# A change to a kernel

A Trainium2 kernel in raw Bass for eight cores. Each change is traced through the code before it is run; then its result is given, and at the end why.

## The inputs

From the reference program:

~~~python
kernel_name = 'mk_prb_d1_jaxref_2048_a9c745'
~~~

The reference program's inputs, by name, type and shape, before any split over the cores:

~~~text
L0_attn_x: float32 [2, 8192, 2048]
L0_attn_Wq: float32 [2048, 2048]
L0_attn_bq: float32 [2048]
L0_attn_Wk: float32 [2048, 512]
L0_attn_bk: float32 [512]
L0_attn_Wv: float32 [2048, 512]
L0_attn_bv: float32 [512]
L0_attn_Wo: float32 [2048, 2048]
L0_attn_bo: float32 [2048]
L0_ffn_wq_gate: int32 [5632, 2048]
L0_ffn_s_gate: float32 [5632]
L0_ffn_wq_up: int32 [5632, 2048]
L0_ffn_s_up: float32 [5632]
L0_ffn_wq_down: int32 [2048, 5632]
L0_ffn_s_down: float32 [2048]
~~~

## The kernel

This version passes the check below. Parts that the changes do not touch are left out, as marked.

~~~python
import collections
import contextlib
import math
import numpy as np
import concourse.bass as bass
import concourse.mybir as mybir
from concourse.bass_utils import run_bass_kernel_spmd
F32 = mybir.dt.float32
BF16 = mybir.dt.bfloat16
U8 = mybir.dt.uint8
AF = mybir.ActivationFunctionType
ALU = mybir.AluOpType
AX = mybir.AxisListType
T = 8192
D = 2048
OWN = 2048
NCH = 16
NHT = 44
NSLOT = 5
EXPS = 1.0 / math.sqrt(128.0)
LN_EPS = 1e-5
UNITS = [(s, h) for s in range(4) for h in range(16)]
PAIRS = [(u, p) for u, (s, _) in enumerate(UNITS) for p in range(8 * (s + 1))]
PAIR_NO = {up: i for i, up in enumerate(PAIRS)}
RING = [(s, g, j) for s in range(4) for g in range(4) for j in range(s + 1)]
RING_NO = {c: n for n, c in enumerate(RING)}
JOB_MM = {"T": 8, "K": 16, "V": 16, "KN": 4, "CK": 1, "Q": 16, "QN": 4, "CQ": 1, "AT": 4, "WO": 16}
# ... lines 28 to 43 stand in the diff
            big = [x for pair in zip(vs, qs) for x in pair] + qs[4:] + ks
            for t, (_, inside) in zip(nxt, vs + ks):
                inside.append((7, t))
# ... lines 47 to 53 left out
        else:
            big = [x for pair in zip(vs, ks) for x in pair]
# ... lines 56 to 75 left out
def schedule():
    bg = collections.deque((job, collections.deque(inside)) for job, inside in job_order())
    cost = {job: JOB_COST[job[0]] / JOB_MM[job[0]] for job, _ in bg}
    seq = []
    at = [0]
    pending = collections.deque()
    done = set()
    def small(job):
        seq.append(("J", job, 0, JOB_MM[job[0]]))
        done.add(job)
        return JOB_COST[job[0]]
    def step_job(n, i):
        job, inside = bg[0]
# ... lines 89 to 93 left out
        m0 = at[0]
        m1 = min(16, m0 + max(1, n), inside[0][0] if inside else 16)
        seq.append(("J", job, m0, m1))
        at[0] = m1
# ... lines 98 to 103 left out
        while job not in done:
# ... lines 105 to 107 left out
        for n, (job, inside) in enumerate(bg):
# ... lines 109 to 113 left out
    def blocked(units_done):
        if not bg:
# ... lines 116 to 123 stand in the diff
    marker = {0: ("Q", 1, 6), 1: ("Q", 2, 6), 2: ("Q", 3, 6), 3: ("WO", 15, 2)}
# ... lines 125 to 154 left out
    for o in range(16):
        seq.append(("J", ("WO", o, 3), 0, 16))
    return seq
# ... lines 158 to 169 stand in the diff
        _open = _m1 < 16
    if _m0 == 0:
        if JOB_MM[_job[0]] == 16:
            _b = _bank
        elif _open:
            _b = 1 - _bank
        else:
            _b = _bank = 1 - _bank
        JOB_NO[_job] = len(JOB_NO)
        JOB_BANK[_job] = (_b, len(BANK_JOBS[_b]))
        BANK_JOBS[_b].append(_job)
SEQ_END = {it[1]: x for x, it in enumerate(SEQ) if it[0] == "J" and it[3] == JOB_MM[it[1][0]]}
SEQ_AV = {it[1]: x for x, it in enumerate(SEQ) if it[0] == "AV"}
WO_LIST = [j for j in JOB_NO if j[0] == "WO"]
WO_NO = {j: n for n, j in enumerate(WO_LIST)}
ROPE_LIST = [j for j in sorted(SEQ_END, key=SEQ_END.get) if j[0] in ("K", "Q")]
ROPE_NO = {j: n for n, j in enumerate(ROPE_LIST)}
WOW_NO = {(o, 0): o for o in range(16)}
WOW_NO.update({(o, 1): 16 + o for o in range(16)})
def wow_buf(k):
# ... lines 190 to 196 stand in the diff
def seq_columns():
    total, at = 0, []
    for it in SEQ:
# ... lines 200 to 202 left out
        elif it[0] == "AV":
            total += 1032
        elif it[0] == "J":
# ... lines 206 to 220 stand in the diff
    took = {"T": 0.7, "V": 0.7, "KN": 1.0, "CK": 0.3, "QN": 0.8, "CQ": 0.3, "AT": 0.55, "WO": 0.8,
            "K": 0.1}
    begins = [c / 2300.0 for c in SEQ_COLS]
# ... lines 224 to 245 left out
    order = []
# ... lines 247 to 250 left out
        item, us, earliest = c[2].pop(0)
# ... lines 252 to 255 left out
    for x, it in enumerate(SEQ):
# ... lines 257 to 260 left out
        if us:
            while chains:
# ... lines 263 to 265 left out
                    break
# ... lines 267 to 278 stand in the diff
            x1 = starts[("T", a + 1, 0)]
            chains.append([begins[x1] - 0.5, x1, [(("ST", a + 2, k), 0.62 if k < 3 else 1.0, 0.0)
                                                  for k in range(4)]])
        elif kind in ("K", "Q"):
            x1 = rope_until[x]
            chains.append([begins[x1] - 0.3, x1, [(("RO", it[1], k), t, ends[x] + 1.2)
                                                  for k, t in enumerate((0.7, 0.7, 0.7, 0.8, 0.5))]])
    for c in list(chains):
        while c in chains:
# ... lines 288 to 293 stand in the diff
    x_own = nc.dram_tensor("x_ownT", [16, 128, OWN], F32, kind="ExternalInput").ap()
    wq = nc.dram_tensor("wq_t", [128, 16, 2048], F32, kind="ExternalInput").ap()
# ... lines 296 to 302 left out
    ktab_in = nc.dram_tensor("ktab", [16, 128, 1024], F32, kind="ExternalInput").ap()
# ... lines 304 to 306 left out
    kt_scr = nc.dram_tensor("kt_scr", [4, 128, T], BF16, kind="Internal").ap()
    v_scr = nc.dram_tensor("v_scr", [4, 128, 64, 129], BF16, kind="Internal").ap()
# ... lines 309 to 314 stand in the diff
        return nc.alloc_sbuf_tensor_at(name, shape, dt, offset=off).ap()
    top = [16896]
    def take(name, shape, dt):
        size = int(np.prod(shape[1:])) * {F32: 4, BF16: 2, U8: 1}[dt]
        ap = at(name, top[0], shape, dt)
        top[0] += (size + 31) & ~31
        return ap
# ... lines 322 to 325 left out
    xb = [take(f"xb{i}", [128, D], F32) for i in range(2)]
    ktab = take("ktab_s", [128, 1024], F32)
    kb = [take(f"kb{i}", [128, 512], F32) for i in range(2)]
    R2 = top[0]
    xoT = take("xoT", [128, 16, 512], BF16)
    wqb = [take(f"wqb{i}", [128, 2048], BF16) for i in range(2)]
    xnb = [take(f"xnb{i}", [128, D], BF16) for i in range(2)]
    R3 = top[0]
    kring = [take(f"kring{i}", [128, 2048], BF16) for i in range(NSLOT)]
# ... lines 335 to 344 stand in the diff
    qtab = take("qtab_s", [128, 1024], F32)
    R3_END = top[0]
# ... lines 347 to 356 left out
    mv = [take(f"mv{i}", [128, 2], F32) for i in range(2)]
    rstd = [take(f"rstd{i}", [128, 1], F32) for i in range(2)]
# ... lines 359 to 364 left out
    mkb = take("mkb", [128, 4], F32)
# ... lines 366 to 371 stand in the diff
    ccol = take("ccol", [128, 16], F32)
    assert top[0] <= 229376, top[0]
    xe = [at(f"xe{i}", R3 + 8192 * i, [128, D], F32) for i in range(4)]
# ... lines 375 to 380 stand in the diff
    WOB = [R1 + 71680, R1 + 75776, R3, R3 + 4096 * NSLOT]
    wob = [at(f"wob{i}", WOB[i], [128, 2048], BF16) for i in range(4)]
    xt = [at(f"xt{i}", R1 + 81920 + 2048 * i, [128, 512], F32) for i in range(3)]
    gu = at("gu", R1, [128, NHT, 1024], BF16)
    xnf = at("xnf", R2, [128, 16, 1024], BF16)
# ... lines 386 to 401 left out
    with contextlib.ExitStack() as stack:
        def sem(name):
            return stack.enter_context(nc.semaphore(name))
# ... lines 405 to 407 left out
        s_vones = sem("v_ones")
        s_wst = [sem(f"wkv_ld{i}") for i in range(6)]
        s_wkv = sem("wkv_cast")
        s_x_ld = [sem(f"x_ld{i}") for i in range(2)]
# ... lines 412 to 426 stand in the diff
        s_dgk = sem("k_max_diag")
# ... lines 428 to 431 left out
        s_cc = sem("c_ready")
# ... lines 433 to 439 stand in the diff
        s_m = sem("p_masked")
        s_av = sem("av_pair")
# ... lines 442 to 448 stand in the diff
        s_g_ld = [sem(f"g_ld{i}") for i in range(2)]
# ... lines 450 to 459 left out
        s_dm = sem("d_mm")
# ... lines 461 to 485 stand in the diff
            if 2 <= j < 6:
                e.wait_ge(s_xe_ld[j - 2], 16)
            else:
# ... lines 489 to 502 stand in the diff
                e.dma_start(out=out[m % 16][:, c0:c0 + 512], in_=dst[tc][:]
                            ).then_inc(s_out[tc], 16)
            e.dma_start(out=xb[0][:], in_=x_in[0:128, :]).then_inc(s_x_ld[0], 16)
            e.dma_start(out=idm_f[:], in_=idm_in[:, :]).then_inc(s_id, 16)
            def load_wkv(i):
                src = wv if i < 4 else wk
                e.dma_start(out=wst[i][:], in_=src[:, 2048 * (i % 4):2048 * (i % 4 + 1)]
                            ).then_inc(s_wst[i % 6], 16)
# ... lines 511 to 542 stand in the diff
                            if v >= 3:
                                job_evicted(e, WO_LIST[v - 3])
                            elif v == 2:
                                roped(e, "Q", 3, 15)
                            else:
                                roped(e, "K", 15, 3)
# ... lines 549 to 587 stand in the diff
                            e.dma_start(out=ft_scr[h][:, s * 512:(s + 1) * 512],
                                        in_=fstg[a % 2][:]).then_inc(s_fst[a % 2], 16)
                            if a == 47:
                                e.wait_ge(s_fst[0], 384)
                                e.wait_ge(s_fst[1], 384)
                                job_done(e, ("K", 15, 3))
                                e.dma_start(out=feat[2][:, :, :], in_=ft_pv[:, :, 1024:1536]
                                            ).then_inc(s_feat[2], 16)
                        elif kind == "WO":
                            w = WO_NO[job]
# ... lines 598 to 617 stand in the diff
                                ).then_inc(s_ring[n % NSLOT], 16)
                    e.dma_start(out=vring[n % NSLOT][:, :, :],
                                in_=v_scr[g][:, 16 * j:16 * j + 16, :]
                                ).then_inc(s_ring[n % NSLOT], 16)
# ... lines 622 to 652 left out
            store_out(31, 1)
# ... lines 654 to 666 stand in the diff
                    s, h = UNITS[u]
                    em = 2 * p - 16 * s
                    if em >= 0:
                        if em % 4 == 2:
                            if i >= 4:
                                e.wait_ge(s_av, i - 3)
# ... lines 673 to 680 left out
                elif it[0] == "J" and it[3] == JOB_MM[it[1][0]]:
# ... lines 682 to 687 stand in the diff
                            e.dma_start(out=wqb[0][:], in_=wq[:, 0]).then_inc(s_wq_ld[0], 16)
                            e.dma_start(out=wqb[1][:], in_=wq[:, 1]).then_inc(s_wq_ld[1], 16)
                        job_evicted(e, *[("T", 4 * a + t, hf) for t in range(4) for hf in range(2)])
                        if a % 4 == 0 and a:
                            job_done(e, ("Q", a // 4 - 1, 15))
                            e.wait_ge(s_xost, 16 * (a // 4))
# ... lines 694 to 696 left out
                            in_=xnT[a % 2].rearrange("p a (t c) -> p a t c", t=4)[:, :, :, 0:32]
# ... lines 698 to 707 stand in the diff
                            load_wo(1)
                    elif kind == "CQ":
                        e.wait_ge(s_crt, 4 * a + b + 1)
                        if a:
# ... lines 712 to 728 stand in the diff
                count[0] += 1
                ins.then_inc(s_seq, 1)
            def settle(e):
                e.wait_ge(s_seq, count[0])
# ... lines 733 to 740 left out
            def ln_stats(j, k):
# ... lines 742 to 747 stand in the diff
                    settle(e)
                    e.bn_aggr(out=mv[i][:], in_=stats[i].rearrange("p a c -> p (a c)")
                              ).then_inc(s_var, 1)
            def ln_norm(j):
                i = j % 2
                e.wait_ge(s_rstd, j + 1)
                if j >= 2:
                    job_done(e, ("T", j - 2, 1))
                e.tensor_scalar(out=xnb[i][:], in0=xbuf[j][:], scalar1=mv[i][:, 0:1],
                                scalar2=rstd[i][:], op0=ALU.subtract,
                                op1=ALU.mult).then_inc(s_xn, 1)
            def cast_gate_up(n):
# ... lines 760 to 766 left out
                e.tensor_scalar(out=wub[pp][:], in0=wu8[pp][:], scalar1=-128.0, scalar2=None,
                                op0=ALU.add).then_inc(s_uc, 1)
            def cast_down(m):
# ... lines 770 to 772 left out
                e.tensor_scalar(out=wdb[m % 2][:], in0=wd8[m % 2][:], scalar1=-128.0,
                                scalar2=None, op0=ALU.add).then_inc(s_dc, 1)
            for k in range(4):
# ... lines 776 to 782 stand in the diff
                tab = ktab if kind == "K" else qtab
                n = 4 * a + b
                dest = ktst[n % 2][:] if kind == "K" else qt[:, b * 512:(b + 1) * 512]
                if k == 0:
                    if b == 0 and kind == "K":
                        e.wait_ge(s_ktab, 16 * (a + 1))
# ... lines 789 to 817 left out
            for item in VORDER:
# ... lines 819 to 828 left out
                if it[0] == "AV":
# ... lines 830 to 842 left out
                    continue
# ... lines 844 to 850 stand in the diff
                        job_done(e, ("K", r - 2, 3))
                        e.wait_ge(s_own, r - 1)
                    job_done(e, job)
                    e.tensor_copy(out=xnT[r % 2][:, 8 * b:8 * b + 8,
                                                 (j % 4) * 128:(j % 4 + 1) * 128],
                                  in_=BKH[bank].rearrange("p (a c) -> p a c", a=8)
                                  ).then_inc(free, 1)
# ... lines 858 to 923 left out
            for F in range(2):
# ... lines 925 to 943 left out
                for m in range(16 * F, 16 * F + 16):
# ... lines 945 to 948 left out
                    for tc in range(2):
# ... lines 950 to 953 left out
                        e.scalar_tensor_tensor(out=dst[tc][:], in0=BK[2 * (m % 4) + tc],
                                               scalar=sds[:, m % 16:m % 16 + 1], in1=acc[tc][:],
                                               op0=ALU.mult, op1=ALU.add).then_inc(s_dev, 1)
        def scalar_program(e):
            def root(j):
                e.wait_ge(s_var, j + 1)
                e.activation(out=lnv[:], in_=mv[j % 2][:, 1:2], func=AF.Ln, bias=eps_c[:]
                             ).then_inc(s_lnv, 1)
# ... lines 962 to 978 stand in the diff
                    e.activation(out=cln[:], in_=csq[n % 2][:], func=AF.Ln).then_inc(s_cln, 1)
# ... lines 980 to 982 left out
                    e.activation(out=croot[:], in_=cln[:], func=AF.Exp, scale=0.5,
                                 bias=cb_c[:]).then_inc(s_crt, 1)
                if it[0] == "S":
# ... lines 986 to 991 left out
                    e.wait_ge(s_s, i + 1)
                    if i >= 4:
                        e.wait_ge(s_av, i - 3)
                    e.activation(out=ptb[i % 4][:, :, c0:512], in_=SB[i % 2][:, :, c0:512],
                                 func=AF.Exp, scale=EXPS, bias=ccol[:, h:h + 1]).then_inc(s_p, 1)
# ... lines 997 to 1003 stand in the diff
                        if n == 0:
# ... lines 1005 to 1008 left out
                        e.activation(out=kb[n % 2][:], in_=BK[bank], func=AF.Identity,
                                     bias=bias).then_inc(free, 1)
                    elif kind == "T" and on_scalar(job):
                        r = a // 4
                        if r >= 2 and a % 4 == 0:
                            job_done(e, ("K", r - 2, 3))
                            e.wait_ge(s_own, r - 1)
                        job_done(e, job)
                        e.activation(out=xnT[r % 2][:, 8 * b:8 * b + 8,
# ... lines 1018 to 1039 stand in the diff
                    e.wait_ge(s_g, 2 * n + tc + 1)
                    if n >= 2:
                        e.wait_ge(s_gu, 2 * (n - 2) + tc + 1)
                    e.activation(out=fgo[2 * (n % 2) + tc][:], in_=BK[4 * (n % 2) + tc],
                                 func=AF.Silu, scale=sgs[:, ht:ht + 1]).then_inc(s_gs, 1)
        def tensor_program(e):
# ... lines 1046 to 1075 left out
            for x, it in enumerate(SEQ):
                if it[0] == "S":
# ... lines 1078 to 1082 left out
                    if p == 0:
                        roped(e, "Q", s, h)
                    if p % 8 == 0 and h % 4 == 0:
# ... lines 1086 to 1091 stand in the diff
                                      lhsT=kring[n % NSLOT][:, kt * 128:(kt + 1) * 128],
                                      rhs=qt[:, h * 512 + c0:(h + 1) * 512], start=True, stop=True)
                    mm.then_inc(s_s, 1)
# ... lines 1095 to 1119 left out
                else:
# ... lines 1121 to 1126 left out
                    if m0 == 0:
# ... lines 1128 to 1136 left out
                        elif kind == "CK":
# ... lines 1138 to 1144 stand in the diff
                            e.wait_ge(s_qsq, 16 * a + 4 * b + 4)
                        elif kind == "CQ":
                            e.wait_ge(s_dgq, 4 * a + b + 1)
                        elif kind == "AT":
# ... lines 1149 to 1155 stand in the diff
                                job_evicted(e, *[("AT", u, 0) for u in range(48, 64)])
                    for m in range(m0, m1):
# ... lines 1158 to 1180 left out
                        elif kind == "CQ":
                            mm = e.matmul(out=BK[bank][:, 0:4], lhsT=ones4[:], rhs=dgq[:],
# ... lines 1183 to 1189 stand in the diff
                                             in_=attb[a % 2][:, m * 128:(m + 1) * 128],
                                             identity=ident_bf[:])
                        else:
                            wb = wow_buf(WOW_NO[(a, 0 if b < 3 else 1)])[0]
# ... lines 1194 to 1240 left out
    wq = np.asarray(L0_attn_Wq, dtype=np.float32)
# ... lines 1242 to 1277 left out
        ktab = np.stack([_rope_tables(perm[512 * r:512 * (r + 1)]) for r in range(16)])
# ... lines 1279 to 1303 left out
~~~

## The check

Each version is built for the chip and then run in the instruction-level simulator with its race detector on. The run must end, and the outputs must be finite and agree with the reference within bounds. A version can fail by a data race, a semaphore race, a deadlock, NaN or inf, wrong values, a read of memory that it has not written, or a refusal by the build. The simulator fills memory that was never written with NaN and refuses most reads of bytes that still belong to an earlier tile. The race detector takes semaphore waits and drains, with what follows from them, as order. Queue order serves between TensorE's matmuls and transposes, except in the row-tile case below; on another engine it does not order a compute instruction's write after an earlier compute instruction's read, whatever the distance. It also counts as data races, when nothing orders them, two engines on one PSUM bank and 32-partition quadrant, reads included; two matmuls from different row tiles of one tiling mode into one bank and quadrant; and two Pool instructions in which different Q7 cores both read or both write the same 16 partitions, the cores being counted from each operand's start partition. A wait on an engine's compute instruction covers its earlier compute instructions. Most reads of SBUF or PSUM bytes last written under another tensor's name are refused, padding included.

## Change 1, to the kernel above

~~~diff
--- before.py
+++ after.py
@@ -28,16 +28,21 @@
 JOB_COST = {"T": 2.5, "K": 16, "V": 16, "KN": 4, "CK": 1, "Q": 16, "QN": 4, "CQ": 1, "AT": 1.2, "WO": 16}
 def job_order():
     jobs = []
-    for r in range(NCH):
+    for r in range(1, NCH):
         nxt = [("T", 4 * (r + 1) + i // 2, i % 2) for i in range(8)] if r + 1 < NCH else []
         vs = [(("V", r, i), []) for i in range(4)]
         ks = [(("K", r, i), []) for i in range(4)]
-        if r == 0:
-            big = vs + ks
-            for i in range(3):
-                vs[i][1].extend([(3, ("T", i + 1, 0)), (9, ("T", i + 1, 1))])
-            for i in range(4):
-                ks[i][1].extend([(4, nxt[2 * i]), (10, nxt[2 * i + 1])])
+        if r == 1:
+            big = vs[0:3] + ks[0:1] + vs[3:4] + ks[1:4]
+            for i in range(2):
+                vs[i][1].extend([(3, ("T", 6 + i, 0)), (9, ("T", 6 + i, 1))])
+            vs[2][1].append((7, nxt[0]))
+            ks[0][1].append((7, nxt[1]))
+            ks[0][1].append((13, ("KN", 0, 0)))
+            vs[3][1].append((7, nxt[2]))
+            ks[1][1].extend([(4, nxt[3]), (10, nxt[4])])
+            ks[2][1].extend([(4, nxt[5]), (10, nxt[6])])
+            ks[3][1].append((7, nxt[7]))
         elif r % 4 == 0:
             s = r // 4 - 1
             qs = [(("Q", s, h), []) for h in range(16)]
@@ -116,8 +121,26 @@
             return True
         job = bg[0][0]
         return job[0] == "Q" and job[1] > 0 and (job[1] - 1) * 16 + job[2] >= units_done
-    small(("T", 0, 0))
-    small(("T", 0, 1))
+    def part(kind, i, m0, m1):
+        seq.append(("J", (kind, 0, i), m0, m1))
+        if m1 == 16:
+            done.add((kind, 0, i))
+    for t in range(4):
+        small(("T", t, 0))
+        small(("T", t, 1))
+        if t < 3:
+            for i in range(t + 1):
+                part("V", i, 4 * t if i < t else 0, 4 * t + 4)
+    for i in range(4):
+        part("V", i, 12 if i < 3 else 0, 16)
+    for q in range(4):
+        if q == 2:
+            small(("T", 4, 0))
+            small(("T", 4, 1))
+        for i in range(4):
+            part("K", i, 4 * q, 4 * q + 4)
+            if q == 3 and i < 2:
+                small(("T", 5, i))
     flush(("CQ", 0, 0), -1)
     seq.append(("S", 0))
     seq.append(("S", 1))
@@ -158,12 +181,19 @@
 SEQ = schedule()
 JOB_NO = {}
 JOB_BANK = {}
-BANK_JOBS = ([], [])
+BANK_JOBS = tuple([] for _ in range(8))
 _bank, _open = 0, False
 for _it in SEQ:
     if _it[0] != "J":
         continue
     _job, _m0, _m1 = _it[1:]
+    if _job[0] in ("K", "V") and _job[1] == 0:
+        if _m0 == 0:
+            _b = 2 + (_job[2] if _job[0] == "V" else (4 + _job[2]) % 6)
+            JOB_NO[_job] = len(JOB_NO)
+            JOB_BANK[_job] = (_b, len(BANK_JOBS[_b]))
+            BANK_JOBS[_b].append(_job)
+        continue
     if JOB_MM[_job[0]] == 16:
         if _m0 == 0:
             _bank = 1 - _bank
@@ -190,7 +220,7 @@
     if k < 16:
         return k % 2, k // 2
     b = (k - 14) % 4
-    return b, (k - 16) // 4 + (8 if b < 2 else 0)
+    return b, (k - 16) // 4
 def ring_last_pair(n):
     s, g, j = RING[n]
     return PAIR_NO[(16 * s + 4 * g + 3, 8 * j + 7)]
@@ -206,15 +236,7 @@
             total += (it[3] - it[2]) * (512 if JOB_MM[it[1][0]] == 16 else 128)
     return at
 SEQ_COLS = seq_columns()
-def ring_trigger():
-    at = {}
-    for n, (s, g, j) in enumerate(RING):
-        x = SEQ_END[("K", 4 * j + 3, 3)]
-        if n >= NSLOT:
-            x = max(x, SEQ_AV[ring_last_pair(n - NSLOT)])
-        at.setdefault(x, []).append(n)
-    return at
-RING_AT = ring_trigger()
+NORM_ACT = 20
 def on_scalar(job):
     return (job[0] == "V" and job[1] < 4) or (job[0] == "T" and job[1] < 16 and job[2] == 1)
 def vector_order():
@@ -267,12 +289,12 @@
                 step(min(late or fit, key=lambda c: c[0]))
             now = max(now, ends[x]) + us
             order.append(("U", x))
-        if it[0] == "J" and it[1] == ("T", 0, 1) and it[3] == 8:
-            order.extend([("ST", 1, k) for k in range(4)] + [("LN", 1)])
+        if it[0] == "J" and it[1] == ("T", 0, 0) and it[3] == 8:
+            order.extend([("ST", 1, k) for k in range(4)])
         if it[0] != "J" or it[3] != JOB_MM[it[1][0]]:
             continue
         kind, a, b = it[1]
-        if kind == "T" and b == 0 and 2 <= a + 1 < 64:
+        if kind == "T" and b == 0 and NORM_ACT <= a + 1 < 64:
             x1 = starts[("T", a + 1, 0)]
             chains.append([begins[x1] - 0.5, x1, [(("LN", a + 1), 1.4, ends[x])]])
         elif kind == "T" and b == 1 and a + 2 < 64:
@@ -288,6 +310,45 @@
             step(c)
     return order
 VORDER = vector_order()
+def places_behind_vector():
+    stores, loads, waiting = {}, {}, []
+    for item in VORDER:
+        if item[0] == "RO" and item[2] == 3 and item[1][0] == "K" or item[0] == "LN":
+            waiting.append(item)
+        elif item[0] == "U":
+            for what in waiting:
+                if what[0] == "RO":
+                    stores[what[1]] = max(item[1], SEQ_END[what[1]])
+                elif what[1] + 2 < 64:
+                    loads[what[1] + 2] = max(item[1], SEQ_END[("T", what[1] - 1, 0)])
+            waiting = []
+    for j in range(8, NORM_ACT + 2):
+        loads[j] = SEQ_END[("T", j - 3, 0)]
+    return stores, loads
+K_STORE, X_LOAD = places_behind_vector()
+X_AT = {}
+for _j in sorted(X_LOAD):
+    X_AT.setdefault(X_LOAD[_j], []).append(_j)
+K_AT = {}
+for _job in sorted(K_STORE, key=ROPE_NO.get):
+    K_AT.setdefault(K_STORE[_job], []).append(_job)
+RING_AHEAD = 81920
+def ring_trigger():
+    at = {}
+    first_use = {RING_NO[(s, h // 4, p // 8)]: i for i, (u, p) in reversed(list(enumerate(PAIRS)))
+                 for s, h in [UNITS[u]]}
+    seq_s = {it[1]: x for x, it in enumerate(SEQ) if it[0] == "S"}
+    for n, (s, g, j) in enumerate(RING):
+        x = K_STORE[("K", 4 * j + 3, 3)]
+        if n >= NSLOT:
+            x = max(x, SEQ_AV[ring_last_pair(n - NSLOT)])
+        need = seq_s[first_use[n]]
+        while SEQ_COLS[x + 1] < SEQ_COLS[need] - RING_AHEAD:
+            x += 1
+        at.setdefault(x, []).append(n)
+    assert all(x > SEQ_END[("Q", 0, 15)] for x, ns in at.items() if NSLOT - 1 in ns)
+    return at
+RING_AT = ring_trigger()
 def build_program():
     nc = bass.Bass("TRN2", target_bir_lowering=False)
     x_in = nc.dram_tensor("x_perm", [T, D], F32, kind="ExternalInput").ap()
@@ -309,6 +370,8 @@
     xo_scr = nc.dram_tensor("xo_scr", [16, 128, OWN], BF16, kind="Internal").ap()
     ft_scr = nc.dram_tensor("ft_scr", [16, 128, OWN], BF16, kind="Internal").ap()
     acc_scr = nc.dram_tensor("acc_scr", [16, 128, OWN], F32, kind="Internal").ap()
+    wq_scr = nc.dram_tensor("wq_scr", [128, 16, 2048], BF16, kind="Internal").ap()
+    wo_scr = nc.dram_tensor("wo_scr", [128, 16, 2048], BF16, kind="Internal").ap()
     xo_pv = xo_scr.rearrange("a p c -> p a c")
     ft_pv = ft_scr.rearrange("a p c -> p a c")
     def at(name, off, shape, dt):
@@ -335,10 +398,12 @@
     vring = [take(f"vring{i}", [128, 16, 129], BF16) for i in range(NSLOT)]
     qt = take("qt", [128, 16 * 512], BF16)
     ptb = [take(f"ptb{i}", [128, 2, 512], BF16) for i in range(4)]
+    AT0 = top[0]
     attb = [take(f"attb{i}", [128, 512], BF16) for i in range(2)]
     fstg = [take(f"fstg{i}", [128, 512], BF16) for i in range(2)]
     ktst = [take(f"ktst{i}", [128, 512], BF16) for i in range(2)]
     vst = [take(f"vst{i}", [128, 4, 129], BF16) for i in range(2)]
+    vstx = [at(f"vstx{i}", AT0 + 2048 * i, [128, 4, 129], BF16) for i in range(2)]
     t1 = take("t1", [128, 512], F32)
     rb = take("rb", [128, 512], F32)
     sqb = [take(f"sqb{i}", [128, 512], BF16) for i in range(4)]
@@ -366,6 +431,9 @@
     csq = [take(f"csq{i}", [128, 4], F32) for i in range(2)]
     cln = take("cln", [128, 4], F32)
     croot = take("croot", [128, 4], F32)
+    negm = take("negm", [128, 1], F32)
+    warm = take("warm", [128, 1], F32)
+    nmr = take("nmr", [128, 1], F32)
     lnv = take("lnv", [128, 1], F32)
     eps_c = take("eps_c", [128, 1], F32)
     cb_c = take("cb_c", [128, 1], F32)
@@ -375,6 +443,8 @@
     idm_f = at("idm_f", R3 + 32768, [128, 256], F32)
     WST = [QT, QT + 8192, QT + 16384, R2, R2 + 8192, R2 + 16384, QT, QT + 8192]
     wst = [at(f"wst{i}", WST[i], [128, 2048], F32) for i in range(8)]
+    wq0 = [wqb[0], wqb[1], at("wq0_2", R3 + 4096 * (NSLOT - 1), [128, 2048], BF16),
+           at("wq0_3", R3 + 4096 * NSLOT + 4128 * (NSLOT - 1), [128, 2048], BF16)]
     xbuf = [xb[0], xb[1]] + xe + [xb[j % 2] for j in range(6, 64)]
     feat = [at(f"feat{i}", R1 + 16384 * i, [128, 16, 512], BF16) for i in range(4)]
     ost = [at(f"ost{i}", R1 + 65536 + 2048 * i, [128, 512], F32) for i in range(3)]
@@ -412,15 +482,21 @@
         s_xe_ld = [sem(f"xe_ld{i}") for i in range(4)]
         s_ktab = sem("ktab_ld")
         s_qtab = sem("qtab_ld")
-        s_wq_ld = [sem(f"wq_ld{i}") for i in range(2)]
+        s_wq_ld = [sem(f"wq_ld{i}") for i in range(4)]
+        s_wqb_ld = [sem(f"wq_bf_ld{i}") for i in range(2)]
+        s_wob_ld = [sem(f"wo_bf_ld{i}") for i in range(4)]
+        s_wqst = [sem(f"wq_st{i}") for i in range(4)]
+        s_wost = [sem(f"wo_st{i}") for i in range(2)]
         s_ring = [sem(f"ring_ld{i}") for i in range(NSLOT)]
         s_var = sem("variance")
         s_lnv = sem("ln_variance")
+        s_negm = sem("negative_mean")
         s_rstd = sem("rstd")
+        s_nmr = sem("negative_mean_rstd")
         s_xn = sem("xn")
         s_seq = sem("vector_order")
-        s_bgmm = [sem(f"bg_mm{i}") for i in range(2)]
-        s_bgev = [sem(f"bg_free{i}") for i in range(2)]
+        s_bgmm = [sem(f"bg_mm{i}") for i in range(8)]
+        s_bgev = [sem(f"bg_free{i}") for i in range(8)]
         s_rope = sem("roped")
         s_ksq = sem("k_squares")
         s_qsq = sem("q_squares")
@@ -433,7 +509,7 @@
         s_own = sem("own_copied")
         s_kst = [sem(f"k_st{i}") for i in range(2)]
         s_vst = [sem(f"v_st{i}") for i in range(2)]
-        s_vst0 = [sem(f"v_st_first{i}") for i in range(2)]
+        s_vst0 = [sem(f"v_st_first{i}") for i in range(4)]
         s_xost = sem("own_st")
         s_s = sem("scores")
         s_p = sem("p_ready")
@@ -442,7 +518,7 @@
         s_att = sem("att_ready")
         s_fst = [sem(f"feat_st{i}") for i in range(2)]
         s_feat = [sem(f"feat_ld{i}") for i in range(3)]
-        s_wo_ld = [sem(f"wo_ld{i}") for i in range(4)]
+        s_wo_ld = [sem(f"wo_ld{i}") for i in range(2)]
         s_xt = [sem(f"xt_ld{i}") for i in range(3)]
         s_ost = [sem(f"acc_st{i}") for i in range(3)]
         s_xnf = sem("xnf_ld")
@@ -461,25 +537,29 @@
         s_dev = sem("d_evicted")
         s_out = [sem(f"out_st{i}") for i in range(2)]
         def bank_of(job):
-            return 6 + JOB_BANK[job][0]
+            b = JOB_BANK[job][0]
+            return 6 + b if b < 2 else b - 2
         def job_done(e, job):
             b, k = JOB_BANK[job]
             e.wait_ge(s_bgmm[b], k + 1)
         def roped(e, *job):
             e.wait_ge(s_rope, ROPE_NO[job] + 1)
         def job_evicted(e, *jobs):
-            for b in range(2):
+            for b in range(8):
                 n = max([JOB_BANK[j][1] + 1 for j in jobs if JOB_BANK[j][0] == b], default=0)
                 if n:
                     e.wait_ge(s_bgev[b], n)
         def store_v(e, a, b):
             job_evicted(e, ("V", a, b))
             e.dma_start(out=v_scr[:, :, 4 * a + b, :].rearrange("g p c -> p g c"),
-                        in_=vst[b % 2][:, :, :]).then_inc((s_vst if a else s_vst0)[b % 2], 16)
+                        in_=v_buffer(a, b)[:, :, :]
+                        ).then_inc(s_vst[b % 2] if a else s_vst0[b], 16)
+        def v_buffer(a, b):
+            return vstx[b - 2] if a == 0 and b >= 2 else vst[b % 2]
         def v_buffer_free(e, a, b):
             n = 4 * a + b
-            if 2 <= n < 6:
-                e.wait_ge(s_vst0[b % 2], 16 * (n // 2))
+            if 4 <= n < 6:
+                e.wait_ge(s_vst0[b % 2], 16)
             elif n >= 6:
                 e.wait_ge(s_vst[b % 2], 16 * ((n - 4) // 2))
         def x_loaded(e, j):
@@ -489,14 +569,23 @@
                 e.wait_ge(s_x_ld[j % 2], 16 if j < 2 else 16 * ((j - 6) // 2 + 2))
         def kv_stored(e, g, r):
             e.wait_ge(s_kst[g % 2], 16 * (2 * r + g // 2 + 1))
-            for i in range(2):
-                e.wait_ge(s_vst0[i], 32)
-                if r:
+            for i in range(4):
+                e.wait_ge(s_vst0[i], 16)
+            if r:
+                for i in range(2):
                     e.wait_ge(s_vst[i], 32 * r)
         LAST_JOBS = sorted(JOB_NO, key=JOB_NO.get)[-2:]
         NPAIR = len(PAIRS)
         EARLY = PAIR_NO[(59, 31)]
         def sync_program(e):
+            def load_wo(k):
+                b, o = wow_buf(k)[0], k % 16
+                if k < 18:
+                    e.wait_ge(s_wost[o % 2], 16 * (o // 2 + 1))
+                else:
+                    e.wait_ge(s_wost[0], 128)
+                    e.wait_ge(s_wost[1], 128)
+                e.dma_start(out=wob[b][:], in_=wo_scr[:, o]).then_inc(s_wob_ld[b], 16)
             def store_out(m, tc):
                 c0 = m // 16 * 1024 + tc * 512
                 e.wait_ge(s_dev, 2 * m + tc + 1)
@@ -511,32 +600,34 @@
             def load_x(j):
                 e.dma_start(out=xbuf[j][:], in_=x_in[128 * j:128 * (j + 1), :]).then_inc(
                     s_xe_ld[j - 2] if 2 <= j < 6 else s_x_ld[j % 2], 16)
-            for i in range(4):
+            for i in range(3):
                 load_wkv(i)
-            for j in range(1, 4):
-                load_x(j)
+                load_x(i + 1)
+            load_wkv(3)
             load_wkv(4)
             load_wkv(5)
+            load_x(4)
             e.dma_start(out=cst[:], in_=cst_in[:, :]).then_inc(s_const, 16)
+            e.wait_ge(s_wkv, 1)
+            load_wkv(6)
+            load_x(5)
+            e.wait_ge(s_wkv, 2)
+            load_wkv(7)
             e.dma_start(out=ktab[:], in_=ktab_in[0]).then_inc(s_ktab, 16)
-            for i in range(6, 8):
-                e.wait_ge(s_wkv, i - 5)
-                load_wkv(i)
-            load_x(4)
-            load_x(5)
             for j in range(6, 8):
                 e.wait_ge(s_xn, j - 5)
                 load_x(j)
             e.dma_start(out=qtab[:], in_=qtab_in[0]).then_inc(s_qtab, 16)
             for x, it in enumerate(SEQ):
+                for j in X_AT.get(x, ()):
+                    e.wait_ge(s_xn, j - 1)
+                    load_x(j)
                 if it[0] == "J":
                     job, m0, m1 = it[1:]
                     kind, a, b = job
-                    if m1 == JOB_MM["T"] and kind == "T" and b == 0 and 8 <= a + 3 < 64:
-                        e.wait_ge(s_xn, a + 2)
-                        e.dma_start(out=xb[(a + 1) % 2][:],
-                                    in_=x_in[(a + 3) * 128:(a + 4) * 128, :]
-                                    ).then_inc(s_x_ld[(a + 1) % 2], 16)
+                    if m0 == 0 and kind == "Q" and a == 0:
+                        e.wait_ge(s_wq_ld[b % 4], 16 * (b // 4 + 1))
+                        e.dma_start(out=wq_scr[:, b], in_=wq0[b % 4][:]).then_inc(s_wqst[b % 4], 16)
                     if m0 == 0 and kind == "WO":
                         w = WO_NO[job]
                         for v in range(3) if w == 0 else [w + 2] if w + 2 < 64 else []:
@@ -549,39 +640,35 @@
                             o, st = WO_LIST[v][1:]
                             e.dma_start(out=xt[v % 3][:], in_=x_own[o][:, st * 512:(st + 1) * 512]
                                         ).then_inc(s_xt[v % 3], 16)
+                    if m1 == JOB_MM[kind] and kind == "Q" and 16 <= 16 * a + b + 2 < 64:
+                        n = 16 * a + b + 2
+                        if n < 18:
+                            for i in range(4):
+                                e.wait_ge(s_wqst[i], 64)
+                        job_done(e, job)
+                        e.dma_start(out=wqb[n % 2][:], in_=wq_scr[:, n % 16]
+                                    ).then_inc(s_wqb_ld[n % 2], 16)
+                    if m1 == JOB_MM[kind] and kind == "WO" and (b == 3 or (b == 2 and a >= 14)):
+                        k = a + (20 if b == 3 else 4)
+                        if k < 32:
+                            job_done(e, job)
+                            load_wo(k)
                     if m1 == JOB_MM[kind]:
-                        if kind == "K":
-                            n = 4 * a + b
-                            roped(e, "K", a, b)
-                            e.dma_start(out=kt_scr[b][:, a * 512:(a + 1) * 512],
-                                        in_=ktst[n % 2][:]).then_inc(s_kst[n % 2], 16)
-                            if b == 3 and a + 1 < NCH:
-                                e.dma_start(out=ktab[:], in_=ktab_in[a + 1]).then_inc(s_ktab, 16)
-                        elif kind == "V":
+                        if kind == "V":
                             if a:
                                 store_v(e, a, b)
-                        elif kind == "KN" and a % 4 == 3:
-                            s = a // 4
-                            roped(e, "K", a, 3)
-                            e.wait_ge(s_own, a + 1)
-                            e.dma_start(out=xo_pv[:, :, s * 512:(s + 1) * 512],
-                                        in_=xoT[:, :, :]).then_inc(s_xost, 16)
-                            if s == 3:
-                                for i in range(2):
-                                    e.wait_ge(s_fst[0], 128 * (i + 1))
-                                    e.wait_ge(s_fst[1], 128 * (i + 1))
-                                    e.dma_start(out=feat[i][:, :, :],
-                                                in_=ft_pv[:, :, i * 512:(i + 1) * 512]
-                                                ).then_inc(s_feat[i], 16)
+                        elif kind == "Q" and a == 3 and b in (2, 5):
+                            i = b // 3
+                            job_evicted(e, ("KN", 15, 0))
+                            e.wait_ge(s_own, 16)
+                            e.wait_ge(s_fst[0], 128 * (i + 1))
+                            e.wait_ge(s_fst[1], 128 * (i + 1))
+                            e.dma_start(out=feat[i][:, :, :], in_=ft_pv[:, :, i * 512:(i + 1) * 512]
+                                        ).then_inc(s_feat[i], 16)
                         elif kind == "Q" and b == 15:
                             if a < 3:
                                 roped(e, "Q", a, 15)
                                 e.dma_start(out=qtab[:], in_=qtab_in[a + 1]).then_inc(s_qtab, 16)
-                            else:
-                                job_done(e, job)
-                                e.wait_ge(s_xost, 64)
-                                e.dma_start(out=xnf[:, :, :], in_=xo_pv[:, :, 0:1024]
-                                            ).then_inc(s_xnf, 16)
                         elif kind == "AT" and a < 48:
                             job_evicted(e, job)
                             s, h = UNITS[a]
@@ -598,20 +685,37 @@
                             job_evicted(e, job)
                             e.dma_start(out=acc_scr[a][:, b * 512:(b + 1) * 512],
                                         in_=ost[w % 3][:]).then_inc(s_ost[w % 3], 16)
+                            if (a, b) == (2, 0):
+                                e.wait_ge(s_xost, 64)
+                                e.dma_start(out=xnf[:, :, :], in_=xo_pv[:, :, 0:1024]
+                                            ).then_inc(s_xnf, 16)
                 if it == ("AV", EARLY):
-                    e.wait_ge(s_s, EARLY + 1)
+                    e.wait_ge(s_av, EARLY + 1)
+                    load_wo(16)
+                    load_wo(17)
                     e.dma_start(out=wg8[0][:], in_=wg_d[:, 0]).then_inc(s_g_ld[0], 16)
                     e.dma_start(out=wu8[0][:], in_=wu_d[:, 0]).then_inc(s_u_ld[0], 16)
                 elif it[0] == "F":
                     e.wait_ge(s_av, NPAIR)
                     e.dma_start(out=wg8[1][:], in_=wg_d[:, 1]).then_inc(s_g_ld[1], 16)
                     e.dma_start(out=wu8[1][:], in_=wu_d[:, 1]).then_inc(s_u_ld[1], 16)
+                for kind, a, b in K_AT.get(x, ()):
+                    n = 4 * a + b
+                    roped(e, "K", a, b)
+                    e.dma_start(out=kt_scr[b][:, a * 512:(a + 1) * 512],
+                                in_=ktst[n % 2][:]).then_inc(s_kst[n % 2], 16)
+                    if b == 3 and a + 1 < NCH:
+                        e.dma_start(out=ktab[:], in_=ktab_in[a + 1]).then_inc(s_ktab, 16)
                 for n in RING_AT.get(x, ()):
                     s, g, j = RING[n]
                     if n >= NSLOT:
                         e.wait_ge(s_av, ring_last_pair(n - NSLOT) + 1)
                     else:
                         e.wait_ge(s_prep, 2)
+                    if n == NSLOT - 1:
+                        job_done(e, ("Q", 0, 15))
+                        e.wait_ge(s_wqst[2], 64)
+                        e.wait_ge(s_wqst[3], 64)
                     kv_stored(e, g, 4 * j + 3)
                     e.dma_start(out=kring[n % NSLOT][:],
                                 in_=kt_scr[g][:, j * 2048:(j + 1) * 2048]
@@ -654,13 +758,18 @@
             e.wait_ge(s_out[0], 512)
             e.wait_ge(s_out[1], 512)
         def gpsimd_program(e):
-            for i in range(2):
-                e.memset(vst[i][:, :, 128:129], 1.0).then_inc(s_vones, 1)
+            for v in vst + vstx:
+                e.memset(v[:, :, 128:129], 1.0).then_inc(s_vones, 1)
             masked = 0
             def load_wo(k):
                 b = wow_buf(k)[0]
                 e.dma_start(out=wob[b][:], in_=wo[:, k % 16]).then_inc(s_wo_ld[b], 16)
             for x, it in enumerate(SEQ):
+                if it[0] == "J" and it[2] == 0:
+                    kind, a, b = it[1]
+                    if kind == "WO" and b == 0:
+                        e.wait_ge(s_wo_ld[a % 2], 16 * (a // 2 + 1))
+                        e.dma_start(out=wo_scr[:, a], in_=wob[a % 2][:]).then_inc(s_wost[a % 2], 16)
                 if it[0] == "S":
                     i = it[1]
                     u, p = PAIRS[i]
@@ -682,6 +791,10 @@
                     kind, a, b = it[1]
                     if kind == "V" and a == 0:
                         store_v(e, a, b)
+                    elif kind == "V" and a == 1 and b == 1:
+                        e.wait_ge(s_xn, 5)
+                        e.dma_start(out=wq0[2][:], in_=wq[:, 2]).then_inc(s_wq_ld[2], 16)
+                        e.dma_start(out=wq0[3][:], in_=wq[:, 3]).then_inc(s_wq_ld[3], 16)
                     elif kind == "K" and b == 3:
                         if a == 0:
                             e.wait_ge(s_wkv, 8)
@@ -698,10 +811,15 @@
                         ).then_inc(s_own, 1)
                     elif kind == "Q":
                         q = 16 * a + b
-                        if q + 2 < 64:
-                            job_done(e, it[1])
-                            e.dma_start(out=wqb[q % 2][:], in_=wq[:, (q + 2) % 16]
-                                        ).then_inc(s_wq_ld[q % 2], 16)
+                        if 1 <= q and q + 3 < 16:
+                            job_done(e, ("Q", 0, q - 1))
+                            e.wait_ge(s_wqst[(q - 1) % 4], 16 * ((q - 1) // 4 + 1))
+                            e.dma_start(out=wq0[(q - 1) % 4][:], in_=wq[:, q + 3]
+                                        ).then_inc(s_wq_ld[(q - 1) % 4], 16)
+                        if b == 13:
+                            e.wait_ge(s_own, 4 * a + 4)
+                            e.dma_start(out=xo_pv[:, :, a * 512:(a + 1) * 512],
+                                        in_=xoT[:, :, :]).then_inc(s_xost, 16)
                         if q == 48:
                             e.wait_ge(s_xn, 64)
                             load_wo(0)
@@ -712,17 +830,10 @@
                             e.wait_ge(s_p, PAIR_NO[(16 * (a - 1) + 4 * b + 3, 8 * a - 1)] + 1)
                         e.tensor_scalar(out=ccol[:, 4 * b:4 * b + 4], in0=croot[:], scalar1=-1.0,
                                         scalar2=None, op0=ALU.mult).then_inc(s_cc, 1)
-                    elif kind == "WO" and b >= 2:
-                        k = WOW_NO[(a, b - 2)] + (2 if a + 2 < 16 and b == 2 else 4)
-                        if k < 32:
-                            job_done(e, it[1])
-                            load_wo(k)
-                elif it == ("AV", EARLY):
-                    e.wait_ge(s_av, EARLY + 1)
-                    load_wo(16)
-                    load_wo(17)
-            e.wait_ge(s_out[0], 512)
-            e.wait_ge(s_out[1], 512)
+                    elif kind == "WO" and b == 2 and a + 2 < 16:
+                        job_done(e, it[1])
+                        e.wait_ge(s_wost[a % 2], 16 * (a // 2 + 1))
+                        load_wo(a + 2)
         def vector_program(e):
             count = [0]
             def mark(ins):
@@ -742,6 +853,8 @@
                 i = j % 2
                 if k == 0:
                     x_loaded(e, j)
+                    if j >= 2:
+                        e.wait_ge(s_xn, j - 1)
                 st = e.bn_stats(out=stats[i][:, k, :], in_=xbuf[j][:, 512 * k:512 * (k + 1)])
                 if k == 3:
                     mark(st)
@@ -776,7 +889,6 @@
                 ln_stats(0, k)
             e.wait_ge(s_id, 16)
             e.tensor_copy(out=ident_bf[:], in_=idm_f[:, 0:128]).then_inc(s_prep, 1)
-            ln_norm(0)
             def rope(job, k):
                 kind, a, b = job
                 src = kb[ROPE_NO[job] % 2]
@@ -844,7 +956,7 @@
                 job = it[1]
                 kind, a, b = job
                 bank = bank_of(job)
-                free = s_bgev[bank - 6]
+                free = s_bgev[JOB_BANK[job][0]]
                 if kind == "T":
                     j, r = a, a // 4
                     if r >= 2 and j % 4 == 0 and b == 0:
@@ -962,17 +1074,38 @@
                 e.wait_ge(s_lnv, j + 1)
                 e.activation(out=rstd[j % 2][:], in_=lnv[:], func=AF.Exp, scale=-0.5
                              ).then_inc(s_rstd, 1)
+            def root_norm(j):
+                i = j % 2
+                e.wait_ge(s_var, j + 1)
+                e.activation(out=negm[:], in_=mv[i][:, 0:1], func=AF.Identity, scale=-1.0
+                             ).then_inc(s_negm, 1)
+                root(j)
+                e.wait_ge(s_rstd, j + 1)
+                e.wait_ge(s_negm, j + 1)
+                e.activation(out=nmr[:], in_=negm[:], func=AF.Identity, scale=rstd[i][:]
+                             ).then_inc(s_nmr, 1)
+                e.wait_ge(s_nmr, j + 1)
+                x_loaded(e, j)
+                if j >= 2:
+                    job_done(e, ("T", j - 2, 1))
+                e.activation(out=xnb[i][:], in_=xbuf[j][:], func=AF.Identity, scale=rstd[i][:],
+                             bias=nmr[:]).then_inc(s_xn, 1)
             def cast_wkv(i):
                 e.wait_ge(s_wst[i % 6], 16 * (i // 6 + 1))
                 dest = wvb if i < 4 else wkb
                 e.activation(out=dest[:, 2048 * (i % 4):2048 * (i % 4 + 1)], in_=wst[i][:],
                              func=AF.Identity).then_inc(s_wkv, 1)
-            root(0)
+            e.wait_ge(s_seq, 1)
+            e.activation(out=warm[:], in_=eps_c[:], func=AF.Ln)
+            root_norm(0)
             cast_wkv(0)
             for x, it in enumerate(SEQ):
                 if it[0] == "J" and it[2] == 0 and it[1][0] == "T" and it[1][2] == 0 \
-                        and 2 <= it[1][1] + 1 < 64:
-                    root(it[1][1] + 1)
+                        and 5 <= it[1][1] + 1 < 64:
+                    if it[1][1] + 1 < NORM_ACT:
+                        root_norm(it[1][1] + 1)
+                    else:
+                        root(it[1][1] + 1)
                 if it[0] == "J" and it[3] == JOB_MM[it[1][0]] and it[1][0] == "CQ":
                     n = 4 * it[1][1] + it[1][2]
                     job_evicted(e, it[1])
@@ -997,7 +1130,7 @@
                 elif it[0] == "J" and it[3] == JOB_MM[it[1][0]]:
                     kind, a, b = job = it[1]
                     bank = bank_of(job)
-                    free = s_bgev[bank - 6]
+                    free = s_bgev[JOB_BANK[job][0]]
                     if kind in ("K", "Q"):
                         n = ROPE_NO[job]
                         bias = bks[:, b:b + 1] if kind == "K" else bqs[:, b:b + 1]
@@ -1018,22 +1151,26 @@
                                                     (a % 4) * 128:(a % 4 + 1) * 128],
                                      in_=BKH[bank].rearrange("p (a c) -> p a c", a=8),
                                      func=AF.Identity).then_inc(free, 1)
-                        if a == 0:
-                            for i in range(1, 4):
-                                cast_wkv(i)
-                            root(1)
+                        if a < 3:
+                            root_norm(a + 1)
+                            cast_wkv(a + 1)
+                        elif a == 3:
+                            cast_wkv(4)
+                            cast_wkv(5)
+                        elif a == 4:
+                            cast_wkv(7)
                     elif kind == "V" and on_scalar(job):
                         n = 4 * a + b
                         if n == 0:
-                            e.wait_ge(s_vones, 2)
+                            e.wait_ge(s_vones, 4)
                         v_buffer_free(e, a, b)
                         job_done(e, job)
-                        e.activation(out=vst[b % 2][:, :, 0:128],
+                        e.activation(out=v_buffer(a, b)[:, :, 0:128],
                                      in_=BK[bank].rearrange("p (g c) -> p g c", g=4),
                                      func=AF.Identity).then_inc(free, 1)
-                        if a == 0 and b >= 2:
-                            cast_wkv(2 * b)
-                            cast_wkv(2 * b + 1)
+                        if a == 0 and b == 3:
+                            root_norm(4)
+                            cast_wkv(6)
             for n in range(2 * NHT):
                 ht = n % NHT
                 for tc in range(2):
@@ -1086,6 +1223,8 @@
                         e.wait_ge(s_ring[n % NSLOT], 32 * (n // NSLOT + 1))
                     if i >= 2:
                         e.wait_ge(s_p, i - 1)
+                    else:
+                        job_evicted(e, *[(kd, 0, j) for kd in ("V", "K") for j in range(4)])
                     for t in range(2):
                         kt = (2 * p + t) % 16
                         mm = e.matmul(out=SB[i % 2][:, t, c0:512],
@@ -1138,7 +1277,10 @@
                             e.wait_ge(s_dgk, 4 * a + 4)
                         elif kind == "Q":
                             q = 16 * a + b
-                            e.wait_ge(s_wq_ld[q % 2], 16 * (q // 2 + 1))
+                            if a == 0:
+                                e.wait_ge(s_wq_ld[b % 4], 16 * (b // 4 + 1))
+                            else:
+                                e.wait_ge(s_wqb_ld[b % 2], 16 * ((q - 16) // 2 + 1))
                             if b == 0:
                                 e.wait_ge(s_own, 4 * (a + 1))
                         elif kind == "QN":
@@ -1149,7 +1291,10 @@
                             e.wait_ge(s_att, a + 1)
                         elif kind == "WO":
                             wb, use = wow_buf(WOW_NO[(a, 0 if b < 3 else 1)])
-                            e.wait_ge(s_wo_ld[wb], 16 * (use + 1))
+                            if b < 3:
+                                e.wait_ge(s_wo_ld[wb], 16 * (use + 1))
+                            else:
+                                e.wait_ge(s_wob_ld[wb], 16 * (use + 1))
                             if a == 0 and b < 3:
                                 e.wait_ge(s_feat[b], 16)
                             if a == 0 and b == 3:
@@ -1183,7 +1328,7 @@
                                           start=True, stop=True)
                         elif kind == "Q":
                             mm = e.matmul(out=BK[bank],
-                                          lhsT=wqb[b % 2][:, m * 128:(m + 1) * 128],
+                                          lhsT=(wqb[b % 2] if a else wq0[b % 4])[:, m * 128:(m + 1) * 128],
                                           rhs=xoT[:, m, :], start=first, stop=last)
                         elif kind == "AT":
                             mm = e.transpose(out=BKH[bank][:, m * 128:(m + 1) * 128],
~~~

### Trace

1. The diff, in order.
- `job_order`: chunk 0 leaves the list; r==1 gets its own interleave with T(6..7), the T jobs of chunk 2 and KN(0).
- `schedule`: T(0..3), V(0,i), K(0,i) are emitted in parts.
- Banks: `BANK_JOBS` grows to 8; chunk 0 K/V get indices 2..7, that is PSUM banks 0..5.
- `wow_buf`: the use count for k>=16 restarts at 0.
- `ring_trigger` is rewritten; `NORM_ACT = 20`, `places_behind_vector`, `X_AT`, `K_AT` are new.
- New DRAM `wq_scr`, `wo_scr`; new SBUF `vstx`, `negm`, `warm`, `nmr`, `wq0`; new semaphores.
- Sync: x loads, K stores, xnf, feat, wq and wo reloads move here.
- Pool: the wq and wo casting loads and `wo_scr` stores.
- Scalar: `root_norm` normalises j<20.
- Tensor: new waits for Q, WO and the first scores.

2. Chunk 0 banks. V i takes index 2+i, so PSUM banks 0..3. K i takes 2+(4+i)%6: K0 is 6 and K1 is 7 (banks 4, 5); K2 is 2 and K3 is 3 (banks 0, 1). `bank_of` returns `b - 2` for these. Does K2 in bank 0 wait for V0's eviction? The m0==0 lines are partly left out; with `JOB_BANK` = (2, 1), a wait of the kind `s_bgev[b] >= k` would serve. The passing code needs such a wait for reuse of banks 6 and 7. Open accumulation groups sit in different banks, so no `first_mm` clears another group; the Trainium skill's zero region is one bank.

3. Small jobs between. T(t,0), T(t,1) have 8 matmuls and take `_b = _bank = 1 - _bank`, with `_open` False at the start; the K/V chunk 0 items `continue` before touching `_open`. T alternates banks 7 and 6. CQ after them is the flushed job. Scores S(0), S(1) write SB, presumably banks 0..3, and AV banks 4 and 5. The added `job_evicted(e, *[(kd, 0, j) ...])` for i<2 covers all six banks: index 2 needs n=2, index 3 needs 2, the others 1. AV follows S on the same engine, so it is behind it. This closes.

4. Partial parts loop. t=0: V0 part 0..4. t=1: V0 4..8, V1 0..8. t=2: V0 8..12, V1 8..12, V2 0..12. After t=3: V0..V2 12..16, V3 0..16. Each V matmul m covers what? V(r,i) yields an output of [128 tokens, 512], stationary xnT tile i, m over the 16 D chunks, so V i needs T(i). But V0 needs weights 4t..4t+4, that is wkv casts in order; `wvb[:, 2048*i]` holds chunks 4i..4i+3. Before t=0's V0 0..4: cast 0 is needed; t=1 needs cast 1; t=2 cast 2; then cast 3. The tensor's wait on s_wkv is in left-out lines (1128 to 1180), keyed perhaps on m as before. In the old code V0 ran all 16 in order with casts arriving, so a per-m wait existed. V1 at 0..8 then uses chunks already waited.

5. Scalar order against it. Scalar runs `root_norm(0)`, `cast_wkv(0)`, then at T(a,1) end: evict T(a,1), `root_norm(a+1)`, `cast_wkv(a+1)` for a<3. T(0,1) evict needs T(0,1), which needs s_xn>=1 from root_norm(0). V0 0..4 needs cast 0 (done). T(1,*) needs root_norm(1), after T(0,1). V0 4..8 needs cast 1, after it. T(3,1): casts 4 and 5. V(0,b) evicts; V(0,3): root_norm(4), cast 6. T(4,0), T(4,1) come at q==2 after K parts 0, 1 using casts 4 and 5. T(4,1) then cast 7; K q=2 uses cast 6 and q=3 uses cast 7. The `it[2]==0` hook gives root(it+1) for 5<=a+1: at T(4,0), root_norm(5). It runs before the T(4,1) evict. Its `job_done(("T",3,1))` is earlier. No cycle.

6. s_wkv loads. wst[4], wst[5] are at R2+8192 and R2+16384 by index 4, 5; index 6 reuses QT, index 7 QT+8192. Load 6 waits `s_wkv` 1 (cast 0 read of wst0 done); load 7 waits 2. Semaphore `s_wst[0]` counts 16 then 32, and load 6 starts after cast 0, which waited for 16. Closed. R2 overlay: wst3..5 cover R2..R2+24576; xoT is [128,16,512] bf16, 16384 bytes; wqb follows at R2+16384 to +24576; xnb starts at R2+24576. So wst5 equals wqb0 and wqb1. Pool loads wqb after `s_wkv` 8. Good. xoT's own copy at K(0,3) also waits 8.

7. Extra wq0 buffers. wq0_2 is kring[4], at R3+16384..20480. xe[i] is at R3+8192*i: xe[2] covers 16384..24576, holding x tile 4. wq0_3 is at R3+20480+16512 = R3+36992, 4096 bytes to 41088, vring[4]. xe[3] is 24576..32768; idm_f is 32768..33792. So wq0_3 overlaps neither; wq0_2 overlaps xe[2], read by `root_norm(4)`. Pool waits `s_xn` 5, tile 4's normalise, which is also after bn_stats(4). QT begins after vring[4], at R3+20480+20640 = R3+41120. No overlap with qt. Closed.

8. wq0[2] loads against ring slot 4. The ring n=4 load waits `job_done(("Q",0,15))` and stores 2 and 3 at 64. Q(0,b) uses wq0[b%4]; loads: b=0,1 in K(0,3), b=2,3 at V(1,1), then q+3 at Q(q) for q in 1..12: q=1 loads b=4 into wq0[0] after job_done Q0 and `s_wqst[0]`>=16. q=12 loads 15. Store counts: four per buffer, 64. The Sync store issues at Q(0,b) m0==0 with `s_wq_ld[b%4]`>=16*(b//4+1). Matches.

9. wqb reload for a>=1. At Q(a,b) end with 16a+b+2>=16: n=16 at Q(0,14), n=17 at Q(0,15). n=16 writes wqb[0], last read by Q(0,12) (b%4==0), while `job_done(Q,0,14)` covers it by TensorE order; stores: s_wqst all 64, meaning Q(0,15)'s store, whose Sync issue is at m0==0 of Q(0,15), *after* Q(0,14)'s end in SEQ. 10. Is that order real? The condition `16 <= 16 * a + b + 2 < 64` first holds at a=0, b=14, with n=16. Since `n < 18`, Sync executes `e.wait_ge(s_wqst[i], 64)` for i=0..3. The only increment of `s_wqst` is Sync's own store at `if m0 == 0 and kind == "Q" and a == 0`, one per b. Buffer 0 has b=0,4,8,12 (64); buffer 1 has b=1,5,9,13 (64); buffer 2 has 2,6,10,14 (64, issued at the start of Q(0,14)). Buffer 3 has 3,7,11 = 48 only; b=15 brings the fourth.

11. Can Q(0,15) start before Q(0,14) ends in SEQ? The list is `zip(vs, qs)` pairs, then `qs[4:] + ks`, so Q 14 precedes Q 15; `step_job` always takes `bg[0]` and continues it through `at[0]`. Of the other jobs, only small ones, such as T and the norm jobs, interleave with it. The item Q(0,15) with m0==0 therefore follows the end of Q(0,14), and Sync walks SEQ in that order. Sync stops at 48 of 64 on `s_wqst[3]`, and the store that would raise it is behind the wait on the same queue.

12. Does another engine release it? Pool waits on `s_wqst` but never increments it, and it issues no wq store. With Sync stopped, the K and V stores, ring loads and qtab loads behind it never issue, so attention cannot start and the run cannot end.

13. Remaining places, briefly. wo: `load_wo(16)` and `load_wo(17)` wait `s_wost` for earlier stores, issued by Pool; at EARLY, `k < 18` waits one store of o 0 and 1, issued at WO(a,0) with m0==0. The place of WO(0,0) against EARLY rests partly on left-out lines. vstx lies over fstg and ktst, with AT0+2048 and AT0+4096 fitting 1032 bytes each; reuse of ktst by K(0,0) against the `s_vst0` stores falls in left-out rope lines.

14. Weighing. The self-wait in steps 9 to 11 is certain on every schedule, since it rests on a single queue's program order. The vstx against ktst ordering is only a possible race, whose waits are not printed. The forecast is a run that hangs at Sync's reload of the sixteenth Wq block.

Verdict before the run: it deadlocks (chance of passing: 4 in 100).

### Result

The version deadlocked.

~~~text
DeadlockException: Deadlock detected!
simulate(): machine quiescent with 5 timeline(s) still parked — deadlock:
  Core 0: SP waits for an instruction of its own.
  Core 0: SP is stuck at I-353 (EventSemaphore, just before kernel.py:649): wq_st3 (Sem132) is 48 and must be >= 64. SP I-357 (DMACopy, kernel.py:630) would add 16, but comes 4 instructions after this wait, on the same engine.
  Core 0: ACT is stuck at I-9057 (EventSemaphore, just before kernel.py:1112): bg_free1 (Sem156) is 52 and must be >= 53. DVE I-4618 (TensorScalarPtr, kernel.py:1006) would add 1, but comes 14 instructions after I-4604, where DVE is stuck; 195 more instructions would add to it.
  Core 0: PL is stuck at I-2324 (EventSemaphore, just before kernel.py:831): c_root (Sem170) is 3 and must be >= 4. ACT I-9061 (Activation, kernel.py:1116) would add 1, but comes 4 instructions after I-9057, where ACT is stuck; 12 more instructions would add to it.
  Core 0: DVE is stuck at I-4604 (EventSemaphore, just before kernel.py:858): x_ld0 (Sem111) is 160 and must be >= 176. SP I-359 (DMACopy, kernel.py:601) would add 16, but comes 6 instructions after I-353, where SP is stuck; 19 more instructions would add to it.
  Core 0: PE is stuck at I-15678 (EventSemaphore, just before kernel.py:1312): bg_free1 (Sem156) is 52 and must be >= 53. ACT I-9081 (Activation, kernel.py:1142) would add 1, but comes 24 instructions after I-9057, where ACT is stuck; 195 more instructions would add to it.
~~~

## Trying a fix

Steps 10 and 11 found it: SP I-353 is that wait on `wq_st3`, 48 of 64, and SP I-357 is Q(0,15)'s store behind it. Block 16 needs only `s_wqst[0]`; block 17 can wait for all four. `load_wo(18)` similarly overwaits on `s_wost[1]`.

~~~diff
--- before.py
+++ after.py
@@ -584,6 +584,5 @@
                     e.wait_ge(s_wost[o % 2], 16 * (o // 2 + 1))
                 else:
-                    e.wait_ge(s_wost[0], 128)
-                    e.wait_ge(s_wost[1], 128)
+                    e.wait_ge(s_wost[o % 2], 128)
                 e.dma_start(out=wob[b][:], in_=wo_scr[:, o]).then_inc(s_wob_ld[b], 16)
             def store_out(m, tc):
@@ -644,5 +643,5 @@
                         n = 16 * a + b + 2
                         if n < 18:
-                            for i in range(4):
+                            for i in range(4 if n == 17 else 1):
                                 e.wait_ge(s_wqst[i], 64)
                         job_done(e, job)
~~~

At Q(0,14), `s_wqst[0]` at 64 covers block 0's store and every read of `wqb[0]`. At Q(0,15) all sixteen stores are already issued, so the wait for all four can be met, and that wait covers the later reloads. Loads 18 and 19 wait for both parities before load 20. The remaining risk is a race or hang in the later K-store, ring or Wo paths that the early stop hid, some resting on left-out lines; a pass is more likely than not. Chance of passing: 70 in 100.

The patched version passed the check.

The run confirms that the narrower wait frees Sync; the patched version was not run on a chip. The patch cures the fault and gives up nothing of the change. "Block 16" is load 16, of block 0. In the forecast, `s_wqst[0]` at 64 does not cover Q(0,12)'s matmul reads of `wqb[0]`; `job_done(e, job)` covers those. The `s_wost` stores are Pool's, so that hunk mends no self-wait and is not proven alone.

## Why change 1 failed

The deciding rule is that an engine cannot reach an instruction that stands behind its own unmet wait. It follows from the message and the code. The Trainium skill's hang-debugging page lists unsatisfiable semaphore waits as a cause of hangs, and its DMA page puts a DMA's semaphore wait on the issuing sequencer, so a chip would hang too (not run).

Before the change, Pool reloaded `wqb` straight from `wq` after `job_done` alone, so no reload waited for a store.

The trace in hindsight. The forecast was right; steps 10 and 11 decided it.

Step 1 is loose in two places. `small` emits the T jobs whole, not in parts. Of the items that "move here", only the Wq and Wo reloads come to Sync from Pool; the x loads, the K stores, `xnf` and `feat` were on Sync before and only change place there.

Step 13 is false in "vstx lies over fstg and ktst, with AT0+2048 and AT0+4096": `AT0 + 2048 * i` for i = 0, 1 gives AT0 and AT0+2048, over attb and fstg. Each 1032-byte tile ends far below ktst at AT0+4096, so step 14's vstx/ktst race has no overlap; the patched version keeps those lines.

Step 12's "attention cannot start" is likely false: c_root is 3, so three CQ roots were done, and `schedule` appends `("S", 0)` right after flushing CQ(0,0).

Step 14's "reload of the sixteenth Wq block" names the wrong block: the load behind the wait has n = 16 and reads `wq_scr[:, n % 16]`, which is block 0.

Steps 2, 4 and 13 leaned on left-out lines; step 3 guessed SB's banks.

To carry over. When a change makes an engine wait for a count that its own instructions raise, count at each trip through the wait the increments that stand before it in that engine's order. Together with what other engines can add, they must reach the count.
